# A change to a kernel

A Trainium2 kernel in Tile. Each change is traced through the code before it is run; then its result is given, and at the end why.

## The inputs

From the reference program:

~~~python
kernel_name = 'mk_adaln_d1_jaxref_r8_cde214'
_drawn_inputs = setup_inputs
def setup_inputs(seed: int=0):
    np.random.seed(seed)
    _w = jnp.asarray
    def _L0_attn_setup():
        import math
        import jax, jax.numpy as jnp
        import numpy as np
        N_HEADS = 16
        D_EMBED = 128
        key = jax.random.key(seed)
        ks = jax.random.split(key, 5)
        b, l, d = (2, 256, D_EMBED)
        return {'x': jax.random.normal(ks[0], (b, l, d), dtype=jnp.float32), 'w_in': jax.random.normal(ks[1], (3 * d, d), dtype=jnp.float32) * 0.02, 'b_in': jax.random.normal(ks[2], (3 * d,), dtype=jnp.float32) * 0.02, 'w_out': jax.random.normal(ks[3], (d, d), dtype=jnp.float32) * 0.02, 'b_out': jax.random.normal(ks[4], (d,), dtype=jnp.float32) * 0.02}
    _L0_attn_in = _L0_attn_setup()
    def _L0_ffn_setup():
        import jax, jax.numpy as jnp
        import numpy as np
        B, S, D, E, F = (2, 256, 128, 14, 256)
        key = jax.random.key(seed)
        k = jax.random.split(key, 4)
        h = jax.random.normal(k[0], (B, S, D), dtype=jnp.float32)
        router_w = jax.random.normal(k[1], (D, E), dtype=jnp.float32) * 0.02
        w1 = jax.random.uniform(k[2], (E, D, F), dtype=jnp.float32, minval=-1.0, maxval=1.0) * float(np.sqrt(6.0 / D))
        w2 = jax.random.uniform(k[3], (E, F, D), dtype=jnp.float32, minval=-1.0, maxval=1.0) * float(np.sqrt(6.0 / F))
        b1 = jnp.zeros((E, F), dtype=jnp.float32)
        b2 = jnp.zeros((E, D), dtype=jnp.float32)
        return {'h': h, 'router_w': router_w, 'w1': w1, 'b1': b1, 'w2': w2, 'b2': b2}
    _L0_ffn_in = _L0_ffn_setup()
    _L0_c = _w((lambda *s: np.random.randn(*s).astype(np.float32) * 0.05)(32, 128))
    _L0_wmod = _w((lambda *s: np.random.randn(*s).astype(np.float32) * 0.05)(128, 6 * 128) * 128 ** (-0.5))
    _d = {'L0_attn_x': _L0_attn_in['x'], 'L0_attn_w_in': _L0_attn_in['w_in'], 'L0_attn_b_in': _L0_attn_in['b_in'], 'L0_attn_w_out': _L0_attn_in['w_out'], 'L0_attn_b_out': _L0_attn_in['b_out'], 'L0_ffn_router_w': _L0_ffn_in['router_w'], 'L0_ffn_w1': _L0_ffn_in['w1'], 'L0_ffn_b1': _L0_ffn_in['b1'], 'L0_ffn_w2': _L0_ffn_in['w2'], 'L0_ffn_b2': _L0_ffn_in['b2'], 'L0_c': _L0_c, 'L0_wmod': _L0_wmod}
    _x0 = _d['L0_attn_x']
    _d['L0_attn_x'] = jax.random.normal(jax.random.fold_in(jax.random.key(seed), 1), (32, 256, 128), dtype=_x0.dtype)
    del _x0
    return _d
def setup_inputs(seed=0):
    import zlib
    import numpy as np
    out = dict(_drawn_inputs(seed))
    spreads = {'L0_ffn_b1': (0.0, 2.0), 'L0_ffn_b2': (0.0, 2.0)}
    factors = {'L0_attn_w_in': 4.175, 'L0_attn_b_in': 8.0, 'L0_attn_w_out': 4.152, 'L0_attn_b_out': 8.0}
    for name, (base, spread) in spreads.items():
        noise = np.random.default_rng([zlib.crc32(name.encode()), seed]).standard_normal(out[name].shape)
        drawn = base * np.exp(spread * noise) if base else spread * noise
        out[name] = jnp.asarray(drawn.astype(out[name].dtype))
    for name, factor in factors.items():
        out[name] = (out[name] * factor).astype(out[name].dtype)
    return out
~~~

## The kernel

This version passes the check below.

~~~python
from contextlib import ExitStack
import concourse.bass as bass
import concourse.tile as tile
from concourse import mybir
from concourse._compat import with_exitstack
from concourse.ap import dram_disjoint_views
from concourse.masks import make_identity
F32 = mybir.dt.float32
FR = mybir.dt.float32r
BF = mybir.dt.bfloat16
I32 = mybir.dt.int32
U32 = mybir.dt.uint32
AF = mybir.ActivationFunctionType
ALU = mybir.AluOpType
AX = mybir.AxisListType
PSUM = bass.MemoryType.PSUM
DRAM = bass.MemoryType.DRAM
H = 16
D = 128
L = 256
E = 14
F = 256
GB = 2
PB = 3
ROW = 3 * D + 2
EPS = 1e-5
SCALE = 8 ** -0.5
NOWHERE = 1 << 20
@with_exitstack
def adaln_block(ctx, tc, x, xT, w_qkv, b_qkv, w_out, b_out, router_w, w1, b1, w2, b2, cT, wmod, out):
    nc = tc.nc
    B = x.shape[0]
    NT = B * 2
    N = B * L
    NG = B // GB
    GT = 2 * GB
    CAP = (N // 1024 + 1) * 1024
    TRASH = E * CAP
    NS = NT + E - 1
    const = ctx.enter_context(tc.tile_pool(name="const", bufs=1))
    dram = ctx.enter_context(tc.tile_pool(name="dram", bufs=1, space=DRAM))
    dramw = ctx.enter_context(tc.tile_pool(name="dramw", bufs=3, space=DRAM))
    sm = ctx.enter_context(tc.tile_pool(name="sm", bufs=3))
    attn = ctx.enter_context(ExitStack())
    psS = attn.enter_context(tc.tile_pool(name="psS", bufs=2, space=PSUM))
    psE = attn.enter_context(tc.tile_pool(name="psE", bufs=2, space=PSUM))
    psM = attn.enter_context(tc.tile_pool(name="psM", bufs=1, space=PSUM))
    wk = attn.enter_context(tc.tile_pool(name="wk", bufs=2, reuse_waits="tile"))
    io = attn.enter_context(tc.tile_pool(name="io", bufs=3, reuse_waits="tile"))
    kpool = attn.enter_context(tc.tile_pool(name="kpool", bufs=1, reuse_waits="tile"))
    NK = 4
    kst = [kpool.tile([128, H, L], FR, name=f"kst{i}") for i in range(NK)]
    def clear(i, eng, h0, h1):
        eng.memset(kst[i][0:96, h0:h1].bitcast(F32), 0.0)
    WC = 2 * F + 2 + D // 2
    W = const.tile([128, E, WC], F32, name="W")
    spare = W.rearrange("p e c -> p (e c)")
    used = [0]
    def scratch(p, n):
        used[0] += n
        return spare[0:p, used[0] - n:used[0]]
    cTs = scratch(128, B)
    wm = scratch(128, 6 * D)
    clear(0, nc.vector, 0, 8)
    wqkv = const.tile([128, 3 * D], F32, name="wqkv")
    bq = scratch(1, 3 * D)
    bqkv = const.tile([3, 3 * D], BF, name="bqkv")
    bo = scratch(B, D)
    wo = const.tile([128, D], F32, name="wo")
    rw = const.tile([128, E], F32, name="rw")
    ident = const.tile([128, 128], F32, name="ident")
    make_identity(nc, ident)
    ones_w = const.tile([3, L], BF, name="ones_w")
    nc.gpsimd.memset(ones_w, 1.0)
    nhalf = const.tile([128, 2], F32, name="nhalf")
    nc.gpsimd.memset(nhalf, -0.5)
    ind = const.tile([128, H], F32, name="ind")
    nc.gpsimd.memset(ind[96:128, :], 0.0)
    for off in (0, 16):
        nc.gpsimd.affine_select(ind[96:128, :], ind[96:128, :], pattern=[[-1, H]], compare_op=ALU.not_equal, fill=1.0, base=-off, channel_multiplier=1)
    clear(0, nc.gpsimd, 8, 16)
    ones_bf = const.tile([128, 128], BF, name="ones_bf")
    ltri = const.tile([128, 128], BF, name="ltri")
    desc = const.tile([128, E], F32, name="desc")
    ebase = const.tile([1, E], F32, name="ebase")
    base_bf = const.tile([128, GT, E], BF, name="base_bf")
    tok = const.tile([128, NT], I32, name="tok")
    jcol = const.tile([128, 1], F32, name="jcol")
    padrow = const.tile([128, ROW], F32, name="padrow")
    padid = const.tile([128, 1], I32, name="padid")
    ncum = const.tile([128, (NG + 1) * GT * E], BF, name="ncum")
    def p_constants():
        nc.gpsimd.memset(ones_bf, 1.0)
        nc.gpsimd.memset(ltri, 1.0)
        nc.gpsimd.affine_select(ltri, ltri, pattern=[[1, 128]], compare_op=ALU.is_gt, fill=0.0, base=0, channel_multiplier=-1)
        nc.gpsimd.iota(desc, [[-1, E]], base=E, channel_multiplier=0, allow_small_or_imprecise_dtypes=True)
        nc.gpsimd.iota(ebase, [[CAP // 128, E]], base=0, channel_multiplier=0, allow_small_or_imprecise_dtypes=True)
        nc.gpsimd.tensor_scalar(ebase, ebase, 128.0, None, ALU.mult)
        nc.gpsimd.iota(base_bf, [[0, GT], [CAP // 128, E]], base=0, channel_multiplier=0, allow_small_or_imprecise_dtypes=True)
        nc.gpsimd.iota(tok, [[128, NT]], base=0, channel_multiplier=1)
        nc.gpsimd.iota(jcol, [[0, 1]], base=0, channel_multiplier=1, allow_small_or_imprecise_dtypes=True)
        nc.gpsimd.memset(padrow, 0.0)
        nc.gpsimd.memset(padid, NOWHERE)
        nc.gpsimd.tensor_copy(padrow[:, ROW - 1:ROW].bitcast(I32), padid)
        nc.gpsimd.memset(ncum[:, 0:E], 0.0)
    modF = const.tile([128, 2, B], F32, name="modF")
    modD = dram.tile([B, 4 * D], F32, name="modD")
    gabD = dram.tile([B, 3, D], BF, name="gabD")
    mo = {}
    def p_load():
        nc.sync.dma_start(cTs, cT)
        nc.sync.dma_start(wm, wmod)
        nc.sync.dma_start(bq, b_qkv)
        nc.sync.dma_start(wqkv, w_qkv)
        nc.sync.dma_start(bo, b_out.partition_broadcast(B))
    def p_load_more():
        nc.sync.dma_start(wo, w_out)
        nc.sync.dma_start(rw, router_w)
    def split(left, room, n):
        parts = room.bitcast(BF).rearrange("b (k c) -> b k c", k=n)
        for i in range(n):
            nc.vector.tensor_copy(parts[:, i, :], left)
            if i < n - 1:
                nc.vector.tensor_tensor(left, left, parts[:, i, :], ALU.subtract)
        return parts
    def p_bias():
        nc.scalar.dma_start(bqkv, split(bq, scratch(1, 9 * D // 2), 3))
    def p_silu():
        sg = mo["sg"] = scratch(128, B)
        nc.scalar.activation(sg, cTs, AF.Exp, scale=-1.0)
        nc.vector.tensor_scalar(sg, sg, 1.0, None, ALU.add)
        nc.vector.reciprocal(sg, sg)
        nc.vector.tensor_tensor(sg, sg, cTs, ALU.mult)
        p = psM.tile([128, 512], F32, name="pm", tag="mA")
        for i in range(2):
            nc.tensor.matmul(p[:, 128 * i:128 * i + B], wm[:, i * D:(i + 1) * D], sg, start=True, stop=True)
        nc.vector.tensor_copy(modF[:, 0, :], p[:, 0:B])
        nc.vector.tensor_scalar(modF[:, 1, :], p[:, 128:128 + B], 1.0, None, ALU.add)
    def p_gates():
        q = psM.tile([128, 512], F32, name="pm", tag="mB")
        nc.tensor.matmul(q[0:B, :], mo["sg"], wm[:, 2 * D:6 * D], start=True, stop=True)
        raw = scratch(B, 4 * D).rearrange("b (c d) -> b c d", c=4)
        nc.scalar.copy(raw, q[0:B, :].rearrange("b (c d) -> b c d", c=4))
        modR = mo["modR"] = scratch(B, 4 * D).rearrange("b (c d) -> b c d", c=4)
        sgn = scratch(B, D)
        ab = scratch(B, D)
        def gate(src, dst):
            nc.vector.scalar_tensor_tensor(ab, raw[:, src, :], -1.0, raw[:, src, :], ALU.mult, ALU.max)
            nc.vector.tensor_scalar(sgn, raw[:, src, :], 0.0, 2.0, ALU.is_ge, ALU.mult)
            nc.vector.tensor_scalar(ab, ab, 0.25, None, ALU.max)
            nc.vector.scalar_tensor_tensor(modR[:, dst, :], sgn, -1.0, ab, ALU.add, ALU.mult)
        gate(0, 0)
        gate(3, 3)
        nc.vector.tensor_scalar(modR[:, 1, :], raw[:, 2, :], 1.0, None, ALU.add)
        nc.vector.tensor_copy(modR[:, 2, :], raw[:, 1, :])
        left = scratch(B, D)
        nc.vector.tensor_tensor(left, modR[:, 0, :], bo, ALU.mult)
        mo["gab"] = split(left, scratch(B, 3 * D // 2), 3)
    def p_store():
        nc.sync.dma_start(modD, mo["modR"].rearrange("b c d -> b (c d)"))
        nc.sync.dma_start(gabD, mo["gab"])
    def p_ones():
        nc.scalar.copy(kst[0][96:128, :, :], ind[96:128, :].unsqueeze(2).to_broadcast([32, H, L]))
    def p_clear(i, eng, h0, h1):
        clear(i, eng, h0, h1)
    def p_rows(i):
        nc.sync.dma_start(kst[i][96:128].bitcast(F32), kst[0][96:128].bitcast(F32))
    srt = dram.tile([TRASH + 128, ROW], F32, name="srt")
    views = dram_disjoint_views(srt, NT + E)
    def w_bias():
        nc.sync.dma_start(srt[TRASH:TRASH + 128, :], padrow)
        nc.gpsimd.memset(W[:, :, 2 * F + 2:], 0.0)
        mo["b2"] = sm.tile([E, D], F32, name="b2", bufs=1)
        nc.sync.dma_start(mo["b2"], b2)
        nc.sync.dma_start(W[:, :, 2 * F:2 * F + 2], b1)
    def w_split():
        parts = split(mo["b2"], sm.tile([E, 3 * D // 2], F32, name="bparts", bufs=1), 3)
        mo["bD"] = dram.tile([E, 3, D], BF, name="bD")
        nc.gpsimd.dma_start(mo["bD"], parts)
    def w_load(e0, e1):
        nc.sync.dma_start(W[:, e0:e1, 0:F], w1[e0:e1].rearrange("e d f -> d e f"))
        for f in range(2):
            nc.sync.dma_start(W[:, e0:e1, F + f * D:F + (f + 1) * D], w2[e0:e1, f * 128:(f + 1) * 128, :].rearrange("e p d -> p e d"))
    def w_parts():
        nc.sync.dma_start(W[0:3, :, 2 * F + 2:].bitcast(BF), mo["bD"].rearrange("e k d -> k e d"))
    st = {}
    events = {}
    def at(slot, fn, *args):
        events.setdefault(slot, []).append((fn, args))
    def bc2(ap):
        return ap.unsqueeze(1).to_broadcast([128, 2, D])
    def stats(src, tag):
        bs = sm.tile([128, 2, 6], F32, name="bs" + tag)
        mv = sm.tile([128, 2, 2], F32, name="mv" + tag)
        for t in range(2):
            nc.vector.bn_stats(bs[:, t, :], src[:, t, :])
        for t in range(2):
            nc.vector.bn_aggr(mv[:, t, :], bs[:, t, :])
        return mv
    def rstd(mv):
        nc.gpsimd.tensor_scalar(mv[:, :, 1], mv[:, :, 1], EPS, None, ALU.add)
        nc.gpsimd.tensor_tensor(mv[:, :, 1], mv[:, :, 1], nhalf, ALU.pow)
    banks = {}
    now = [0]
    turn = [0]
    TAIL = 8 * (B - 1) + 9
    def bank(name, tag):
        if now[0] < TAIL:
            return psM.tile([128, 512], F32, name=name, tag=tag)
        turn[0] = (turn[0] + 1) % 4
        if turn[0] % 2:
            return psS.tile([128, 4, L], F32, name="pS")[:, 0:2, :].rearrange("p a c -> p (a c)")
        return psM.tile([128, 512], F32, name=name, tag=("mA", "mB")[turn[0] // 2])
    def shared(kind, half):
        if banks.get(kind, (None, -1))[1] != now[0]:
            banks[kind] = (bank(kind, "mB" if kind == "X3" else "mA"), now[0])
        return banks[kind][0][:, half * 256:half * 256 + 256]
    def f_load(b):
        s = st["f", b] = {}
        s["x"] = io.tile([128, 2, D], F32, name="xt", bufs=8)
        nc.sync.dma_start(s["x"], x[b].rearrange("(t p) d -> p t d", p=128))
        s["xT"] = io.tile([128, L], F32, name="xT")
        nc.sync.dma_start(s["xT"], xT[b])
    def f_stats(b):
        s = st["f", b]
        s["mv"] = stats(s["x"], "1")
    def f_pow(b):
        rstd(st["f", b]["mv"])
    def f_store_mr(b):
        s = st["f", b]
        s["mr"] = dramw.tile([4, 128], F32, name="mr")
        nc.sync.dma_start(s["mr"].rearrange("c p -> p c"), s["mv"].rearrange("p t w -> p (t w)"))
    def f_load_mr(b):
        s = st["f", b]
        s["MR"] = io.tile([128, 2, 2, 128], F32, name="MR", bufs=2)
        nc.sync.dma_start(s["MR"].rearrange("p t w c -> p (t w c)"), s["mr"].rearrange("c p -> (c p)").partition_broadcast(128))
    def f_center(b):
        s = st["f", b]
        s["hT"] = io.tile([128, L], F32, name="hT", bufs=6)
        h3 = s["hT"].rearrange("p (t c) -> p t c", t=2)
        xc = wk.tile([128, 2, 128], F32, name="xc", bufs=1)
        nc.gpsimd.tensor_tensor(xc, s["xT"].rearrange("p (t c) -> p t c", t=2), s["MR"][:, :, 0, :], ALU.subtract)
        nc.gpsimd.tensor_tensor(xc, xc, s["MR"][:, :, 1, :], ALU.mult)
        nc.gpsimd.tensor_scalar(h3, xc, modF[:, 1, b:b + 1], modF[:, 0, b:b + 1], ALU.mult, ALU.add)
    def f_proj(b, i):
        s = st["f", b]
        if i == 0:
            s["pq"] = psM.tile([128, 2, L], F32, name="pq", tag="mB")
        c = slice(i * D, (i + 1) * D)
        nc.tensor.matmul(s["pq"][:, i, :], bqkv[:, c], ones_w, start=True, stop=False)
        nc.tensor.matmul(s["pq"][:, i, :], wqkv[:, c], s["hT"], start=False, stop=True)
    def f_qk(b):
        s = st["f", b]
        s["q32"] = wk.tile([128, 2, L], F32, name="q32")
        nc.scalar.copy(s["q32"], s["pq"])
    def f_hi(b):
        s = st["f", b]
        s["hi"] = wk.tile([128, 2, L], FR, name="hi")
        nc.vector.tensor_copy(s["hi"], s["q32"])
    def f_lo(b):
        s = st["f", b]
        s["lo"] = wk.tile([128, 2, L], FR, name="lo")
        nc.gpsimd.tensor_tensor(s["lo"], s["q32"], s["hi"].bitcast(F32), ALU.subtract)
    def f_store_hi(b):
        s = st["f", b]
        s["qk"] = dramw.tile([2, 128, 3, L], F32, name="qk")
        hi = s["hi"].bitcast(F32)
        nc.sync.dma_start(s["qk"][0, :, 0:2, :], hi[:, 0:1, :].to_broadcast([128, 2, L]))
        nc.sync.dma_start(s["qk"][1, :, 0:3:2, :], hi[:, 1:2, :].to_broadcast([128, 2, L]))
    def f_store_lo(b):
        s = st["f", b]
        lo = s["lo"].bitcast(F32)
        nc.sync.dma_start(s["qk"][0, :, 2, :], lo[:, 0, :])
        nc.sync.dma_start(s["qk"][1, :, 1, :], lo[:, 1, :])
    def f_stack(b):
        s = st.pop(("f", b))
        qs = wk.tile([128, 4, L], FR, name="qs", bufs=4)
        nc.sync.dma_start(qs[0:96].bitcast(F32), s["qk"][0].rearrange("(g r) k c -> (r k) g c", g=4))
        ks = kst[b % NK]
        kv = s["qk"][1].rearrange("(g j r) k c -> j (r k) g c", g=4, j=4)
        k4 = ks.rearrange("p (g j) c -> p j g c", j=4)
        for j in range(4):
            nc.sync.dma_start(k4[24 * j:24 * j + 24, j].bitcast(F32), kv[j])
        st["a", b] = {"x": s["x"], "hT": s["hT"], "qs": qs, "ks": ks}
    def score_chunk(b, i):
        t, g = divmod(i, 4)
        s = st["a", b]
        p = s["pS", i] = psS.tile([128, 4, L], F32, name="pS")
        for u in range(2):
            nc.tensor.matmul(p[:, 2 * u:2 * u + 2, :], s["qs"][0:96, g, t * 128:(t + 1) * 128], s["ks"][0:96, 4 * g + 2 * u:4 * g + 2 * u + 2, :], start=True, stop=True)
    def score_max(b, i):
        t, g = divmod(i, 4)
        s = st["a", b]
        if i == 0:
            s["nm"] = sm.tile([128, 2, H], F32, name="nm", bufs=2)
        nc.vector.tensor_reduce(s["nm"][:, t, 4 * g:4 * g + 4], s.pop(("pS", i)), AX.X, ALU.max, negate=True)
    def m_parts(b):
        s = st["a", b]
        nm = s["nm"]
        parts = s["parts"] = sm.tile([128, 2, 2, H], FR, name="parts", bufs=2)
        nc.gpsimd.tensor_copy(parts[:, :, 0, :], nm)
        nc.gpsimd.tensor_tensor(parts[:, :, 1, :], nm, parts[:, :, 0, :].bitcast(F32), ALU.subtract)
    def m_rows(b):
        s = st["a", b]
        s["pmt"] = bank("pmt", "mA")
        nc.tensor.transpose(s["pmt"][0:64, 0:128], s["parts"].rearrange("p t k h -> p (t k h)").bitcast(F32), ident)
    def m_store(b):
        s = st["a", b]
        mt = wk.tile([64, 128], FR, name="mt")
        nc.scalar.copy(mt, s["pmt"][0:64, 0:128])
        for t in range(2):
            nc.sync.dma_start(s["qs"][96:128, :, t * 128:(t + 1) * 128].bitcast(F32),
                              mt[32 * t:32 * t + 32, :].bitcast(F32).unsqueeze(1).to_broadcast([32, 4, 128]))
    def exp_chunk(b, i):
        t, h2 = divmod(i, 8)
        s = st["a", b]
        if i == 0:
            s["den"] = sm.tile([128, 2, H], F32, name="den", bufs=3)
        p = psE.tile([128, 2, L], F32, name="pE")
        nc.tensor.matmul(p, s["qs"][:, h2 // 2, t * 128:(t + 1) * 128], s["ks"][:, 2 * h2:2 * h2 + 2, :], start=True, stop=True)
        for u in range(2):
            ex = wk.tile([128, L], F32, name="ex")
            nc.scalar.activation(ex, p[:, u, :], AF.Exp, scale=SCALE, accum_out=s["den"][:, t, 2 * h2 + u:2 * h2 + u + 1])
    def b_load(b):
        s = st["a", b]
        s["mb"] = io.tile([128, 3, D], F32, name="mb")
        nc.sync.dma_start(s["mb"].rearrange("p c d -> p (c d)"), modD[b:b + 1, 0:3 * D].partition_broadcast(128))
    def b_gate(b):
        s = st["a", b]
        if b % 4 == 0:
            n = min(4, B - b)
            st["gab"] = io.tile([3, 4, D], BF, name="gab", bufs=2)
            nc.sync.dma_start(st["gab"][:, 0:n, :], gabD[b:b + n].rearrange("b k d -> k b d"))
        if b % GB == 0:
            st["pay", b // GB] = wk.tile([128, GT, ROW], F32, name="pay", bufs=PB)
        s["pay"] = st["pay", b // GB][:, 2 * (b % GB):2 * (b % GB) + 2, :]
        nc.sync.dma_start(s["pay"][:, :, 2 * D:3 * D], modD[b:b + 1, 3 * D:4 * D].to_broadcast([2, D]).partition_broadcast(128))
    def b_sum(b):
        s = st["a", b]
        s["s"] = sm.tile([128, 2, H], F32, name="s", bufs=2)
        nc.vector.reciprocal(s["s"], s["den"])
    def b_scale(b):
        s = st["a", b]
        nc.vector.tensor_tensor(s["s"], s["s"], s["den"], ALU.mult)
    def b_wog(b):
        s = st["a", b]
        s["wog"] = wk.tile([128, D], F32, name="wog")
        nc.gpsimd.tensor_tensor(s["wog"], wo, s["mb"][:, 0, :], ALU.mult)
    def b_val(b):
        s = st["a", b]
        s["pv"] = shared("X1", 1)
        for t in range(2):
            c = slice(t * 128, (t + 1) * 128)
            nc.tensor.matmul(s["pv"][:, c], ones_w[:, 0:128], bqkv[:, 2 * D:3 * D], start=True, stop=False)
            nc.tensor.matmul(s["pv"][:, c], s["hT"][:, c], wqkv[:, 2 * D:3 * D], start=False, stop=True)
    def b_opt(b):
        s = st["a", b]
        s["o"] = wk.tile([128, 2, D], F32, name="o")
        nc.vector.tensor_tensor(s["o"].rearrange("p t (h d) -> p (t h) d", d=8), s["pv"][:, 0:L].rearrange("p (h d) -> p h d", d=8),
                                s["s"].rearrange("p t h -> p (t h)").unsqueeze(2).to_broadcast([128, 2 * H, 8]), ALU.mult)
    def b_optT(b):
        s = st["a", b]
        s["po"] = shared("X2", 0)
        for t in range(2):
            nc.tensor.transpose(s["po"][:, t * 128:(t + 1) * 128], s["o"][:, t, :], ident)
    def b_oT(b):
        s = st["a", b]
        s["oT"] = wk.tile([128, L], F32, name="oT")
        nc.scalar.copy(s["oT"], s["po"][:, 0:L])
    def b_proj(b):
        s = st["a", b]
        s["po"] = shared("X3", 0)
        for t in range(2):
            nc.tensor.matmul(s["po"][:, t * 128:(t + 1) * 128], ones_w[:, 0:128], st["gab"][:, b % 4, :], start=True, stop=False)
            nc.tensor.matmul(s["po"][:, t * 128:(t + 1) * 128], s["oT"][:, t * 128:(t + 1) * 128], s["wog"], start=False, stop=True)
    def b_x1(b):
        s = st["a", b]
        x1 = s["x1"] = s["pay"][:, :, D:2 * D]
        nc.vector.tensor_tensor(x1, s["po"][:, 0:L].rearrange("p (t d) -> p t d", t=2), s["x"], ALU.add)
    def b_stats(b):
        s = st["a", b]
        s["mv"] = stats(s["x1"], "2")
    def b_pow(b):
        rstd(st["a", b]["mv"])
    def b_center(b):
        s = st["a", b]
        h2 = s["h2"] = s["pay"][:, :, 0:D]
        nc.gpsimd.tensor_tensor(h2, s["x1"], s["mv"][:, :, 0:1].to_broadcast([128, 2, D]), ALU.subtract)
        nc.gpsimd.tensor_tensor(h2, h2, s["mv"][:, :, 1:2].to_broadcast([128, 2, D]), ALU.mult)
    def b_mod(b):
        s = st["a", b]
        nc.gpsimd.tensor_tensor(s["h2"], s["h2"], bc2(s["mb"][:, 1, :]), ALU.mult)
        nc.gpsimd.tensor_tensor(s["h2"], s["h2"], bc2(s["mb"][:, 2, :]), ALU.add)
    def b_transpose(b):
        s = st["a", b]
        s["pT"] = shared("X2", 1)
        for t in range(2):
            nc.tensor.transpose(s["pT"][:, t * 128:(t + 1) * 128], s["h2"][:, t, :], ident)
    def b_h2T(b):
        s = st["a", b]
        s["h2T"] = wk.tile([128, L], F32, name="h2T")
        nc.vector.tensor_copy(s["h2T"], s["pT"][:, 0:L])
    def b_logits(b):
        s = st["a", b]
        s["pl"] = shared("X4", 1)
        for t in range(2):
            nc.tensor.matmul(s["pl"][:, t * E:(t + 1) * E], s["h2T"][:, t * 128:(t + 1) * 128], rw, start=True, stop=True)
    def b_keep(b):
        s = st.pop(("a", b))
        if b % GB == 0:
            st["lg", b // GB] = wk.tile([128, GT, E], F32, name="lg")
        lg = st["lg", b // GB]
        nc.vector.tensor_copy(lg[:, 2 * (b % GB):2 * (b % GB) + 2, :], s["pl"][:, 0:2 * E].rearrange("p (t e) -> p t e", e=E))
    def bc(ap, n):
        return ap.unsqueeze(2).to_broadcast([128, GT, n])
    def r_max(g):
        s = st["r", g] = {}
        s["mx"] = sm.tile([128, GT], F32, name="mx")
        nc.vector.tensor_reduce(s["mx"], st["lg", g], AX.X, ALU.max)
    def r_shift(g):
        lg = st["lg", g]
        nc.vector.tensor_tensor(lg, lg, bc(st["r", g]["mx"], E), ALU.subtract)
    def r_exp(g):
        s = st["r", g]
        s["ex"] = wk.tile([128, GT, E], F32, name="rex")
        nc.scalar.activation(s["ex"], st["lg", g], AF.Exp)
    def r_total(g):
        s = st["r", g]
        s["sw"] = sm.tile([128, GT], F32, name="sw")
        nc.vector.tensor_reduce(s["sw"], s["ex"], AX.X, ALU.add)
    def r_weight(g):
        sw = st["r", g]["sw"]
        nc.vector.reciprocal(sw, sw)
    def r_note(g):
        s = st["r", g]
        pay = st["pay", g]
        sw = s["sw"]
        nc.gpsimd.tensor_copy(pay[:, :, 3 * D], sw)
        nc.gpsimd.tensor_copy(pay[:, :, 3 * D + 1].bitcast(I32), tok[:, g * GT:(g + 1) * GT])
    def r_equal(g):
        s = st["r", g]
        s["pr"] = wk.tile([128, GT, E], F32, name="pr")
        nc.vector.scalar_tensor_tensor(s["pr"], st["lg", g], 0.0, desc.unsqueeze(1).to_broadcast([128, GT, E]), ALU.is_equal, ALU.mult)
    def r_first(g):
        s = st["r", g]
        s["mp"] = sm.tile([128, GT], F32, name="mp")
        nc.vector.tensor_reduce(s["mp"], s["pr"], AX.X, ALU.max)
    def r_onehot(g):
        s = st["r", g]
        s["oh"] = wk.tile([128, GT, E], BF, name="oh")
        nc.vector.tensor_tensor(s["oh"], s["pr"], bc(s["mp"], E), ALU.is_equal)
    def r_count(g):
        s = st["r", g]
        for i in range(GT):
            c = (g * GT + i) * E
            nc.gpsimd.tensor_tensor(ncum[:, c + E:c + 2 * E], ncum[:, c:c + E], s["oh"][:, i, :], ALU.add)
    def r_rank(g):
        s = st["r", g]
        s["pk"] = shared("X4", 0)
        pkv = s["pk"][:, 0:GT * E]
        nc.tensor.matmul(pkv, ltri, s["oh"].rearrange("p t e -> p (t e)"), start=True, stop=False)
        nc.tensor.matmul(pkv, ones_bf, ncum[:, g * GT * E:(g + 1) * GT * E], start=False, stop=False)
        nc.tensor.matmul(pkv, ones_bf, base_bf.rearrange("p t e -> p (t e)"), start=False, stop=True)
    def r_place(g):
        s = st["r", g]
        s["pos"] = wk.tile([128, GT, E], F32, name="pos")
        nc.vector.tensor_tensor(s["pos"], s["pk"][:, 0:GT * E].rearrange("p (t e) -> p t e", e=E), s["oh"], ALU.mult)
    def r_slot(g):
        s = st["r", g]
        s["pf"] = sm.tile([128, GT], F32, name="pf")
        nc.vector.tensor_reduce(s["pf"], s["pos"], AX.X, ALU.add)
    def r_index(g):
        s = st["r", g]
        s["pi"] = sm.tile([128, GT], U32, name="pi")
        nc.vector.tensor_copy(s["pi"], s["pf"])
    def r_scatter(g, i):
        s = st["r", g]
        pay = st["pay", g]
        nc.gpsimd.indirect_dma_start(
            out=views[g * GT + i], out_offset=bass.IndirectOffsetOnAxis(ap=s["pi"][:, i:i + 1], axis=0),
            in_=pay[:, i, :], in_offset=None, bounds_check=TRASH - 1, oob_is_err=False)
    lst = sm.tile([1, 256], I32, name="lst", bufs=1)
    def l_pads():
        pc = bank("pc", "mB")
        nc.tensor.matmul(pc[:, 0:E], ones_bf, ncum[:, NT * E:(NT + 1) * E], start=True, stop=True)
        cnt = sm.tile([128, E], F32, name="cnt")
        nc.vector.tensor_copy(cnt, pc[:, 0:E])
        pad = sm.tile([1, E], I32, name="pad")
        nc.vector.tensor_tensor(pad, cnt[0:1, :], ebase, ALU.add)
        for e in range(E):
            r = nc.sync.value_load(pad[0:1, e:e + 1], min_val=0, max_val=TRASH - 128)
            nc.sync.dma_start(views[NT + e][bass.ds(r, 128), :], padrow)
        st["cnt"] = cnt
    def l_list():
        cnt = st["cnt"]
        ci = sm.tile([128, E], I32, name="ci")
        nc.vector.tensor_scalar(ci, cnt, 127.0, None, ALU.add)
        nc.vector.tensor_scalar(ci, ci, 7, None, ALU.arith_shift_right)
        nt = sm.tile([128, E], F32, name="nt")
        nc.vector.tensor_copy(nt, ci)
        T = nt
        for s in (1, 2, 4, 8):
            T2 = sm.tile([128, E], F32, name="T2")
            nc.vector.tensor_copy(T2[:, 0:s], T[:, 0:s])
            nc.vector.tensor_tensor(T2[:, s:], T[:, s:], T[:, 0:E - s], ALU.add)
            T = T2
        le = sm.tile([128, E], F32, name="le")
        nc.vector.tensor_scalar(le, T, jcol, None, ALU.is_le)
        ej = sm.tile([128, 1], F32, name="ej")
        nc.vector.tensor_reduce(ej, le, AX.X, ALU.add)
        nc.vector.tensor_tensor(le, le, nt, ALU.mult)
        bf = sm.tile([128, 1], F32, name="bf")
        nc.vector.tensor_reduce(bf, le, AX.X, ALU.add)
        nc.vector.tensor_tensor(bf, jcol, bf, ALU.subtract)
        nc.vector.tensor_scalar(bf, bf, 128.0, None, ALU.mult)
        ok = sm.tile([128, 1], F32, name="ok")
        nc.vector.tensor_scalar(ok, ej, float(E), None, ALU.is_lt)
        nc.vector.tensor_tensor(bf, bf, ok, ALU.mult)
        je = sm.tile([128, 2], F32, name="je")
        nc.vector.scalar_tensor_tensor(je[:, 0:1], ej, float(CAP), bf, ALU.mult, ALU.add)
        nc.vector.tensor_scalar(je[:, 1:2], ej, float(E - 1), None, ALU.min)
        pj = bank("pj", "mB")
        for i in range(2):
            nc.tensor.matmul(pj[0:1, i * 128:(i + 1) * 128], je[:, i:i + 1], ident, start=True, stop=True)
        nc.vector.tensor_copy(lst, pj[0:1, 0:256])
    FRONT = [(-30, f_load), (-27, f_stats), (-25, f_pow), (-23, f_store_mr), (-20, f_load_mr), (-16, f_center), (-14, f_proj, 0), (-13, f_proj, 1), (-12, f_qk),
             (-11, f_hi), (-10, f_store_hi), (-10, f_lo), (-8, f_store_lo), (-6, f_stack)]
    LAG = 14
    BACK = [(8, m_parts), (10, m_rows), (11, m_store), (20, b_load), (23, b_sum), (24, b_scale), (24, b_val), (25, b_opt), (27, b_wog),
            (28, b_optT), (29, b_oT), (28, b_gate), (31, b_proj), (32, b_x1), (34, b_stats), (35, b_pow), (36, b_center), (37, b_mod),
            (44, b_transpose), (45, b_h2T), (46, b_logits), (47, b_keep)]
    ROUTE = [(49, r_max), (50, r_shift), (50, r_equal), (51, r_first), (51, r_exp), (52, r_onehot), (53, r_total), (54, r_weight), (53, r_count),
             (54, r_rank), (55, r_place), (55, r_note), (56, r_slot), (57, r_index)]
    SCATTER = (58, 61, 65, 69)
    LATE = {b_sum: 22, b_scale: 22, b_val: 22, b_opt: 23, b_wog: 23, b_optT: 24, b_oT: 25, b_gate: 24, b_proj: 26, b_x1: 27, b_stats: 28,
            b_pow: 28, b_center: 29, b_mod: 30, b_transpose: 32, b_h2T: 33, b_logits: 34, b_keep: 35, r_max: 36, r_shift: 36, r_equal: 36,
            r_first: 36, r_onehot: 36, r_exp: 37, r_count: 37, r_rank: 38, r_place: 39, r_total: 39, r_slot: 39, r_weight: 39, r_index: 39, r_note: 39}
    def slot_of(b, t, fn):
        if b >= B - 2 and fn in LATE:
            t = LATE[fn]
        elif b >= B - 2 and t >= SCATTER[0]:
            t = 40 + SCATTER.index(t)
        elif 8 * b + t > TAIL:
            return (8 * b + t + TAIL) // 2
        return 8 * b + t
    for b in range(B):
        for t, fn, *args in FRONT + BACK:
            at(slot_of(b, t, fn), fn, b, *args)
        for i in range(8):
            at(8 * b + i - 1, score_chunk, b, i)
            at(8 * b + i, score_max, b, i)
            at(8 * b + i + LAG, exp_chunk, b, 2 * i)
            at(8 * b + i + LAG, exp_chunk, b, 2 * i + 1)
        if b % GB == GB - 1:
            for t, fn in ROUTE:
                at(slot_of(b, t, fn), fn, b // GB)
            for i in range(GT):
                at(slot_of(b, SCATTER[i], r_scatter), r_scatter, b // GB, i)
    at(8 * (B - 1) + 38, l_pads)
    at(8 * (B - 1) + 41, l_list)
    for t, fn, *args in ((-30, p_load), (-27, p_silu), (-26, p_ones), (-24, p_clear, 1, nc.gpsimd, 0, 8), (-17, p_clear, 1, nc.gpsimd, 8, 16), (-19, p_bias), (-19, p_gates), (-11, p_store),
                         (-15, p_clear, 2, nc.gpsimd, 0, 16), (-9, p_clear, 3, nc.vector, 0, 16), (1, p_rows, 1), (5, p_rows, 2), (9, p_rows, 3), (2, p_load_more), (2, p_constants),
                         (30, w_bias), (36, w_split), (44, w_parts)):
        at(t, fn, *args)
    for e in range(0, E, 2):
        at(48 + 4 * e, w_load, e, e + 2)
    def rank(ev):
        fn, args = ev
        if fn is exp_chunk:
            return 2 + 2 * (args[1] % 2)
        return {score_chunk: 0, score_max: 1}.get(fn, 3)
    with tc.manual_schedule():
        for slot in sorted(events):
            now[0] = slot
            for fn, args in sorted(events[slot], key=rank):
                fn(*args)
    attn.close()
    ex = ctx.enter_context(tc.tile_pool(name="ex", bufs=3, reuse_waits="tile"))
    psA = ctx.enter_context(tc.tile_pool(name="psA", bufs=2, space=PSUM, reuse_waits="tile"))
    psH = ctx.enter_context(tc.tile_pool(name="psH", bufs=3, space=PSUM, reuse_waits="tile"))
    psY = ctx.enter_context(tc.tile_pool(name="psY", bufs=3, space=PSUM, reuse_waits="tile"))
    oviews = dram_disjoint_views(out, NS)
    AHEAD = 6
    loads, picks = [], []
    tiles = [{} for _ in range(NS)]
    def e_load(j):
        s = tiles[j]
        with ExitStack() as after:
            if j >= AHEAD:
                after.enter_context(tc.issue_after(loads[j - AHEAD].ins))
            r = nc.sync.value_load(lst[0:1, j:j + 1], min_val=0, max_val=TRASH)
        s["a"] = ex.tile([128, ROW], F32, name="a", bufs=12)
        loads.append(nc.sync.dma_start(s["a"], srt[bass.ds(r, 128), :]))
    def e_pick(j):
        s = tiles[j]
        with ExitStack() as after:
            if j >= 4:
                after.enter_context(tc.issue_after(picks[j - 4].ins))
            e = nc.vector.value_load(lst[0:1, 128 + j:129 + j], min_val=0, max_val=E - 1)
        s["w"] = ex.tile([128, WC], F32, name="w", bufs=4)
        picks.append(nc.vector.tensor_copy(s["w"], W[:, bass.ds(e, 1), :].rearrange("p o c -> p (o c)")))
    def e_transpose(j):
        s = tiles[j]
        pa = psA.tile([128, 512], F32, name="pa")
        nc.tensor.transpose(pa[:, 0:128], s["a"][:, 0:D], ident)
        s["aT"] = ex.tile([128, 128], F32, name="aT")
        nc.scalar.copy(s["aT"], pa[:, 0:128])
    def e_hidden(j):
        s = tiles[j]
        ph = psH.tile([128, 2, L], F32, name="ph")
        s["hs"] = ex.tile([128, 2, 128], F32, name="hs")
        for f in range(2):
            nc.tensor.matmul(ph[:, f, 0:128], s["w"][:, f * 128:(f + 1) * 128], s["aT"], start=True, stop=True)
        for f in range(2):
            nc.scalar.activation(s["hs"][:, f, :], ph[:, f, 0:128], AF.Gelu, bias=s["w"][:, 2 * F + f:2 * F + f + 1])
    def e_out(j):
        s = tiles[j]
        s["py"] = psY.tile([128, 512], F32, name="py")
        pyv = s["py"][:, 0:D]
        nc.tensor.matmul(pyv, ones_bf[0:3, :], s["w"][0:3, 2 * F + 2:].bitcast(BF), start=True, stop=False)
        for f in range(2):
            nc.tensor.matmul(pyv, s["hs"][:, f, :], s["w"][:, F + f * D:F + (f + 1) * D], start=False, stop=f == 1)
    def e_store(j):
        s = tiles[j]
        a = s["a"]
        y = ex.tile([128, D], F32, name="y", bufs=6)
        nc.vector.scalar_tensor_tensor(y, s["py"][:, 0:D], a[:, 3 * D:3 * D + 1], a[:, 2 * D:3 * D], ALU.mult, ALU.mult)
        nc.vector.tensor_tensor(y, y, a[:, D:2 * D], ALU.add)
        nc.gpsimd.indirect_dma_start(
            out=oviews[j], out_offset=bass.IndirectOffsetOnAxis(ap=a[:, 3 * D + 1:3 * D + 2].bitcast(U32), axis=0),
            in_=y, in_offset=None, bounds_check=N - 1, oob_is_err=False)
    STAGES = [(0, e_load), (4, e_pick), (6, e_transpose), (7, e_hidden), (8, e_out), (9, e_store)]
    for k in range(NS + 9):
        for lag, fn in reversed(STAGES):
            if 0 <= k - lag < NS:
                fn(k - lag)
def laid_out(inputs):
    import numpy as np
    i = {k: np.asarray(v) for k, v in inputs.items()}
    w_in = i["L0_attn_w_in"].reshape(H, 3, 8, D)
    b_in = i["L0_attn_b_in"].reshape(H, 3, 8)
    a = {
        "x": i["L0_attn_x"],
        "xT": i["L0_attn_x"].transpose(0, 2, 1),
        "w_qkv": w_in.transpose(3, 1, 0, 2).reshape(D, 3 * D),
        "b_qkv": b_in.transpose(1, 0, 2).reshape(1, 3 * D),
        "w_out": i["L0_attn_w_out"].T,
        "b_out": i["L0_attn_b_out"],
        "router_w": i["L0_ffn_router_w"],
        "w1": i["L0_ffn_w1"],
        "b1": i["L0_ffn_b1"].reshape(E, 2, 128).transpose(2, 0, 1),
        "w2": i["L0_ffn_w2"],
        "b2": i["L0_ffn_b2"],
        "cT": i["L0_c"].T,
        "wmod": i["L0_wmod"],
    }
    return {k: np.ascontiguousarray(v) for k, v in a.items()}
def kernel(**inputs):
    import concourse.bacc as _bacc
    from concourse.bass_utils import run_bass_kernel_spmd as _run
    nc = _bacc.Bacc("TRN2", target_bir_lowering=False, num_devices=1)
    arrays = laid_out(inputs)
    args = {}
    for name, a in arrays.items():
        args[name] = nc.dram_tensor(name, a.shape, mybir.dt.from_np(a.dtype), kind="ExternalInput").ap()
    B = arrays["x"].shape[0]
    out = nc.dram_tensor("out", (B * L, D), F32, kind="ExternalOutput").ap()
    with tile.TileContext(nc, schedule_with_timeline_sim=True) as tc:
        adaln_block(tc, out=out, **args)
    r = _run(nc, [arrays], core_ids=[0])
    return r.results[0]["out"].reshape(B, L, D)
~~~

## The check

Each version is built for the chip and then run in the instruction-level simulator with its race detector on. The run must end, and the outputs must be finite and agree with the reference within bounds. A version can fail by a data race, a semaphore race, a deadlock, NaN or inf, wrong values, a read of memory that it has not written, or a refusal by the build. The simulator fills memory that was never written with NaN and refuses most reads of bytes that still belong to an earlier tile. Tile gives a tile its slot at its first write; tiles of one tag take their slots in the order in which the code first writes them, while other ready work may be reordered; a deadlock over slots is found when the kernel is built.

## Change 1, to the kernel above

~~~diff
--- before.py
+++ after.py
@@ -549,8 +549,8 @@
         for i in range(8):
             at(8 * b + i - 1, score_chunk, b, i)
             at(8 * b + i, score_max, b, i)
-            at(8 * b + i + LAG, exp_chunk, b, 2 * i)
-            at(8 * b + i + LAG, exp_chunk, b, 2 * i + 1)
+            for n in (2 * i, 2 * i + 1):
+                at(8 * b + i + LAG - max(0, 3 - (8 * b + i) * 3 // 48), exp_chunk, b, n)
         if b % GB == GB - 1:
             for t, fn in ROUTE:
                 at(slot_of(b, t, fn), fn, b // GB)
~~~

### Trace

1. The diff has one hunk. The two `exp_chunk` registrations, formerly at slot `8 * b + i + LAG`, move to `8 * b + i + LAG - max(0, 3 - (8 * b + i) * 3 // 48)`. Accesses moved: `psE` tag `pE`, `wk` tag `ex`, `sm` tag `den`, and reads of `qs` and `ks` on all 128 partitions. No shape, tag, `bufs` value or engine changes. The loop variable `n` takes 2i and 2i+1, so the set of calls is unchanged.

2. The slots, with m = 8b+i. Precedence gives `(m*3)//48`, which is m//16. For m = 0..15 the shift is 3, for 16..31 it is 2, for 32..47 it is 1, and from 48 on it is 0.
   - First trips: m=0 lands in slot 11 (formerly 14) and m=1 in slot 12.
   - Middle: m=15 lands in 26, m=16 in 28, m=31 in 43, m=32 in 45, m=47 in 60, m=48 in 62.
   - Last, with B=32: m=255 lands in 269, unchanged.
   
   Slots rise strictly, so no two m values share one, and chunk order is preserved. Slots 27, 44 and 61 hold no exp chunk.

3. Do the `psE` and `ex` rotations still hold? Each `pE` tile is written by one matmul and read by two activations inside the same `exp_chunk` call, and `ex` is only written there. Call order is unchanged, so tiles of each tag are first written in the same sequence. This closes.

4. Are `den` consumers still later? The last chunk of b=0 is i=7, in slot 18; `b_sum` is at 23. For b=2, m=23 lands in 35 and `b_sum` in 39. `den` is created at `i == 0`, where the argument is 2i=0, and that call still comes first. This closes too.

5. Is `ks` ready? `kst[0][96:128]` is filled by `p_ones` at slot -26; rows 0:96 are zeroed by the two `clear(0, ...)` calls ahead of all slots and get their key blocks from `f_stack(0)` at -6. `kst[1]` gets its rows from `p_rows, 1` at slot 1, and its first exp chunk is m=8, slot 19. `kst[2]`: `p_rows` at 5 and exp at 28. `kst[3]`: 9 and m=24, slot 36. The reuse of `kst[0]` by `f_stack(4)` at slot 26 follows b=0's last chunk at 18. All of these close.

6. Is `qs` ready? Rows 0:96 come from `nc.sync.dma_start(qs[0:96].bitcast(F32), ...)` in `f_stack`. Rows 96:128 have one writer, in `m_store`: `nc.sync.dma_start(s["qs"][96:128, :, t * 128:(t + 1) * 128]...)`. Its entry is `(11, m_store)`. `m_store` is absent from `LATE`, so b=0 gives slot 11. The exp matmul takes `s["qs"][:, h2 // 2, t * 128:(t + 1) * 128]`, with no 0:96 cut, so it needs those rows. `exp_chunk(0, 0)` is now in slot 11 as well.

7. Which is emitted first within slot 11? `rank` gives `exp_chunk` the value `2 + 2 * (args[1] % 2)`, so chunk 0 has rank 2, chunk 1 has rank 4, and `m_store` takes the default 3. `sorted(events[slot], key=rank)` therefore runs `exp_chunk(0, 0)`, then `m_store(0)`, then `exp_chunk(0, 1)`. Chunk 0 is traced before the only write of rows 96:128; chunk 1 is traced after it.

8. Could Tile still place the DMA ahead? Dependencies follow the traced accesses: the read comes first and the DMA write second, which makes a write-after-read. The DMA waits for the matmul, so the semaphores enforce the wrong order and there is no unordered pair to call a race. There is no cycle either, since `m_rows` at slot 10 does not depend on exp.

9. What do the bytes hold? `qs` has `bufs=4`, and b=0 takes its first slot in a pool whose storage this code has not used before. Rows 96:128 of it were never written; the simulator holds NaN there. The matmul contracts over all 128 partitions, and a zero or one in `ks` does not remove a NaN.

10. Other batches. For b=1, m=8 lands in slot 19 = 8+11, again ahead of `m_store(1)`, in the second fresh `qs` slot. For b=2, m=16 lands in 28 against `m_store` at 27: in order. For b=4, m=32 lands in 45 against 43: in order. The fault is confined to chunk 0 of batches 0 and 1.

11. Weighing. The fault is certain on every schedule: the exp matmul of batch 0, chunk 0 consumes 32 partitions of `qs` before their writer. Left to run, the NaN would reach `den` and, through `b_sum` and `b_scale`, the output; but the unwritten read comes first. Races, deadlock and refusals over space found no support. The forecast is a failure by a read of unwritten memory, with NaN as the nearest alternative label.

Verdict before the run: it reads memory that it has not written, or goes out of bounds (chance of passing: 3 in 100).

### Result

The version read memory that it had not written, or went out of bounds.

~~~text
RuntimeError: Attempt to read data for sbuf tensor qs_246 (id: 52) accessed memory that's partially uninitialized
~~~

## Trying a fix

Steps 6 to 9 found it: `qs_246` is a `qs` tile whose rows 96:128 `exp_chunk` reads in slot 11 before `m_store` writes them. `m_store` must precede both chunks there; ranking it below 2 supplies that for batches 0 and 1 and keeps every new slot.

~~~diff
--- before.py
+++ after.py
@@ -569,5 +569,5 @@
         if fn is exp_chunk:
             return 2 + 2 * (args[1] % 2)
-        return {score_chunk: 0, score_max: 1}.get(fn, 3)
+        return {score_chunk: 0, score_max: 1, m_store: 1.5}.get(fn, 3)
     with tc.manual_schedule():
         for slot in sorted(events):
~~~

In slots 11 and 19 `m_store` now precedes both chunks, so each matmul waits for the DMA into the part of rows 96:128 that it reads. Its input from `m_rows` comes one slot earlier and needs no exp result, so no cycle forms. Later batches also get `m_store` slightly earlier, with `mt` still rotating in order and no tile added. The remaining risk is a slot wait near `TAIL`, where `m_rows(31)` and `m_store(31)` land in 257 and 258, still in order. Chance of passing: 93 in 100.

The patched version passed the check.

The pass confirms that no unwritten read remains. It does not show safety at other shifts, and the patched version was not run on a chip. The patch cures the fault: `m_store` is now traced before both chunks, and every slot of the change stays. It also changes the order elsewhere: in later batches too, such as slot 43, the `nc.scalar.copy` of `m_store` now comes before the activations of both of another batch's exp chunks. Starting chunks 0 and 1 together one slot later in batches 0 and 1 would be another place to mend; chunk 0 cannot move alone, because `s["den"]` is created in its call and chunk 1 uses it.

## Why change 1 failed

The check's text gives the rule: bytes of a tile must be written before they are read. Before the change, `LAG` kept each batch's first exp chunk at 8b+14, at least three slots after its `m_store` at 8b+11 (slot 258 for batch 31), so the order within a slot never mattered between these two.

A chip could be harmed too: by the traced order the matmul takes whatever rows 96:128 held in place of the negated maxima. `b_sum` and `b_scale` form den times its reciprocal, so finite nonzero sums nearly cancel the error, while overflow or NaN would reach the output. Not run.

The trace in hindsight. Steps 6, 7 and 10 decided it: the full-height read of `qs` with its single writer for rows 96:128, the ranks 2 against 3, and the confinement to chunk 0 of batches 0 and 1. One slot that step 10 leaves out can be added: for b=3, m=24 lands in 36 against `m_store` at 35. The result bears out step 9's statement that a fresh `qs` slot held unwritten bytes, and agrees with step 8's reading, since no race was reported first. The patched version changed only the rank of `m_store` and passed, which fits step 7's account of the tie.

To carry over. When a stage is moved earlier in a slot schedule, compare its new slot with every writer of each partition range it reads, and when the slots tie, let the sort rank decide which is traced first.
